# A change to a kernel

A Trainium2 kernel in Tile. Each change is traced through the code before it is run; then its result is given, and at the end why.

## The kernel

This version passes the check below. Parts that the changes do not touch are left out, as marked.

~~~python
import math
from contextlib import ExitStack
import concourse.bass as bass
import concourse.tile as tile
from concourse import mybir
from concourse.bass import ts
from concourse.masks import make_identity
from concourse._compat import with_exitstack
FP = mybir.dt.float32
I32 = mybir.dt.int32
AF = mybir.ActivationFunctionType
ALU = mybir.AluOpType
AX = mybir.AxisListType
PSUM = bass.MemoryType.PSUM
P = 128
EPS = 1e-5
L2_EPS = 1e-12
HEADS = 16
# ... lines 19 to 37 left out
):
    nc = tc.nc
    B, N, D = x.shape
    DC = D // P
    T = B * N
    NT = T // P
# ... lines 44 to 46 left out
    QB = 512
    QT = QB // P
    NBLK = T // QB
    NJ = N // P
    PAIR = 2
    E = router.shape[1]
    I2 = w1.shape[2]
    I = I2 // 2
    FC = E * I // P
    IR = I - P
    TOP = 2
    SETS = ((0, (NBLK - 1) * QT), ((NBLK - 1) * QT, NT))
    FULL = -((E * (P - 1) - TOP * SETS[0][1] * P) // P)
    ONES = TOP * SETS[0][1] + E
    ALL = (TOP * NT * P + E * (P - 1)) // P
    PARTS = 3
    xt = x.rearrange("b (t p) d -> p (b t) d", p=P)
    ot = out.rearrange("b (t p) d -> p (b t) d", p=P)
    const = ctx.enter_context(tc.tile_pool(name="const", bufs=1))
    keep = ctx.enter_context(tc.tile_pool(name="keep", bufs=1))
    xs = keep.tile([P, NT, D], FP, name="xs")
    WEIGHT, TO, BATCH, ROW = D, D + 1, D + 2, D + 4
    rows = keep.tile([P, NT, ROW], FP, name="rows")
    hT = rows[:, :, :D].rearrange("p t (c q) -> p t c q", q=P)
    chosen = keep.tile([P, NT, TOP, E], FP, name="chosen")
    share = keep.tile([P, NT], FP, name="share")
    place = keep.tile([P, NT, TOP], FP, name="place")
    place_i = keep.tile([P, NT, TOP], I32, name="place_i")
    second_to = keep.tile([P, NT], I32, name="second_to")
    at_w1 = keep.tile([P, ALL], I32, name="at_w1")
    at_w2 = keep.tile([P, ALL], I32, name="at_w2")
    wkv_sb = const.tile([P, DC, 2 * DH], FP, name="wkv_sb")
    wq_sb = const.tile([P, DC, HID], FP, tag="wq", name="wq_sb")
    wout_sb = const.tile([P, HEADS, D], FP, name="wout_sb")
    rt_sb = const.tile([P, DC, E], FP, name="rt_sb")
    cT_sb = const.tile([P, DC, B], FP, name="cT_sb")
    gn_col = const.tile([P, DC], FP, name="gn_col")
# ... lines 84 to 88 left out
    for t in range(QT):
        nc.sync.dma_start(out=xs[:, t, :], in_=xt[:, t, :])
# ... lines 91 to 93 left out
    for t in range(QT, TPB):
        nc.sync.dma_start(out=xs[:, t, :], in_=xt[:, t, :])
    nc.sync.dma_start(out=wq_sb[:, :, QB:], in_=wq_in[:, :, QB:])
    nc.sync.dma_start(out=wmod_sb[:, :, 2 * D :], in_=wmod_in[:, :, 2 * D :])
    nc.sync.dma_start(out=xs[:, TPB:, :], in_=xt[:, TPB:, :])
    nc.sync.dma_start(out=wout_sb, in_=wout.rearrange("(h p) n -> p h n", p=P))
    nc.sync.dma_start(out=rt_sb, in_=router.rearrange("(c p) e -> p c e", p=P))
    ident = const.tile([P, P], FP, name="ident")
    make_identity(nc, ident)
    ones = const.tile([P, P], FP, name="ones")
    nc.vector.memset(ones, 1.0)
    before = const.tile([P, P], FP, name="before")
    nc.gpsimd.affine_select(
# ... lines 107 to 117 stand in the diff
    gb = const.tile([P, B, D], FP, name="gb")
    one_cb = const.tile([P, D], FP, name="one_cb")
    sb = const.tile([P, D], FP, name="sb")
    latest = {}
    def rsqrt(out, src, scale, add):
        nc.gpsimd.tensor_scalar(out, src, scale, add, ALU.mult, ALU.add)
        latest["pool"] = nc.gpsimd.tensor_tensor(
            out, out, minus_half[:, : out.shape[1]], ALU.pow
        ).ins
    def statistics(pool, rows, n, name):
        mv = pool.tile([P, QT, 2], FP, tag="mv", name=f"mv_{name}")[:, :n, :]
        for i, row in enumerate(rows):
            st = pool.tile([P, 6], FP, tag="st", name=f"st_{name}_{i}")
# ... lines 131 to 135 left out
    dram = ctx.enter_context(tc.tile_pool(name="dram", bufs=1, space=bass.MemoryType.DRAM))
    sorted_x = dram.tile([ALL * P, ROW], FP, name="sorted_x")
    results = dram.tile([(TOP * NT + ALL) * P, D], FP, name="results")
    class Scattered:
        def __init__(self, name):
            self.name, self.all = name, []
        def alone(self, ins, reason, keep=()):
            tc.declare_no_dep(ins, group=self.name, keep=keep, reason=reason)
            tc.add_to_no_dep_group(self.name, ins)
        def add(self, ins):
            self.alone(ins.ins, "each writes rows of its own")
            self.all.append(ins.ins)
        def read(self, ins, n):
            assert n <= len(self.all)
            self.alone(ins.ins, "the others write other rows", self.all[:n])
            for s in self.all[:n]:
                tc.add_manual_dep(
                    ins.ins,
                    s.name,
                    mybir.DependencyInfo(mybir.DependencyClass.Sync, mybir.DependencyReason.DATA),
                    reason="reads what they wrote",
# ... lines 157 to 163 stand in the diff
        work = attn.enter_context(tc.tile_pool(name="work", bufs=2))
        small = attn.enter_context(tc.tile_pool(name="small", bufs=4))
        ps_s = attn.enter_context(tc.tile_pool(name="ps_s", bufs=3, space=PSUM))
        ps_o = attn.enter_context(tc.tile_pool(name="ps_o", bufs=2, space=PSUM))
        ps_m = attn.enter_context(tc.tile_pool(name="ps_m", bufs=3, space=PSUM))
        gout_bc = work.tile([P, QT, D], FP, tag="proj", name="gout_bc", bufs=1)[:, 0, :]
        nc.sync.dma_start(out=gout_bc, in_=g_out.partition_broadcast(P))
        sc = small.tile([P, DC, B], FP, tag="sc", name="sc", bufs=1)
        nc.scalar.activation(sc, cT_sb, AF.Silu)
        scb = work.tile([P, DC, B, P], FP, tag="scb", name="scb", bufs=1)
        nc.vector.tensor_copy(scb, sc.unsqueeze(3).to_broadcast([P, DC, B, P]))
        def mod_row(b, lo, n, name):
            ps = ps_m.tile([P, 2 * D], FP, tag="mm", name=f"{name}_{b}")
            for c in range(DC):
                nc.tensor.matmul(
                    ps[:, :n],
# ... lines 180 to 184 left out
            return ps
        def modulate_in(b):
            ps = mod_row(b, 0, 2 * D, "s_c")
            nc.vector.tensor_scalar(one_ca[:, b, :], ps[:, D:], 1.0, None, ALU.add)
            nc.scalar.copy(sa[:, b, :], ps[:, :D])
        def gate(dst, b, lo, name):
            ps = mod_row(b, lo, D, name)
            g = work.tile([P, D], FP, tag="h", name=f"g_{name}{b}")
            nc.vector.tensor_copy(g, ps[:, :D])
            mag = work.tile([P, D], FP, tag="z", name=f"mag_{name}{b}")
            nc.vector.scalar_tensor_tensor(mag, g, -1.0, g, ALU.mult, ALU.max)
            nc.vector.tensor_scalar(mag, mag, 0.25, None, ALU.max)
            nc.vector.tensor_scalar(g, g, 0.0, 2.0, ALU.is_ge, ALU.mult)
            nc.vector.scalar_tensor_tensor(dst, g, -1.0, mag, ALU.add, ALU.mult)
        def gate_a(b):
            gate(gg[:, b, :], b, 2 * D, "ga")
            nc.vector.tensor_tensor(gg[:, b, :], gg[:, b, :], gout_bc, ALU.mult)
        def gate_b(b):
            gate(gb[:, b, :], b, 5 * D, "gb")
        def modulate_moe(b):
            ps = mod_row(b, 3 * D, 2 * D, "s_b")
            nc.vector.tensor_scalar(one_cb, ps[:, D:], 1.0, None, ALU.add)
            nc.scalar.copy(sb, ps[:, :D])
        def tables():
# ... lines 209 to 214 stand in the diff
                nc.vector.tensor_copy(rows[:, :, TO].bitcast(I32), second_to)
                nc.vector.tensor_scalar(second_to, second_to, 1, None, ALU.add)
                for b in range(B):
                    nc.vector.memset(rows[:, b * TPB : (b + 1) * TPB, BATCH:], float(b))
        def clear_sorted():
            zero = work.tile([P, ROW], FP, tag="h", name="zero")
            nc.vector.memset(zero, 0.0)
            by_tile = sorted_x.rearrange("(m p) d -> p m d", p=P)
            nc.sync.dma_start(out=by_tile, in_=zero.unsqueeze(1).to_broadcast([P, ALL, ROW]))
            nobody = work.tile([P, ALL, 1], I32, tag="z", name="nobody")
            nc.gpsimd.iota(nobody, [[P, ALL]], base=TOP * NT * P, channel_multiplier=1)
            with nc.allow_non_contiguous_dma(reason="one number of each row"):
                nc.sync.dma_start(out=by_tile[:, :, TO : TO + 1].bitcast(I32), in_=nobody)
        w1_at = []
        def load_w1():
            w1_sb = keep.tile([P, E, DC, I2], FP, tag="w1", name="w1_sb")
# ... lines 231 to 233 left out
            w1_at.append(w1_sb)
        def load_w2():
            w2s = const.tile([P, E, 2, D], FP, tag="wq", name="w2s")
# ... lines 237 to 240 left out
            w1_at.append(w2s)
        kT = big.tile([P, T], FP, name="kT")
        vs = big.tile([P, NT, DH], FP, name="vs")
        def normalised(src, n, scale, name):
            return scaled(src, n, lengths(src, n, scale, name), name)
        def lengths(src, n, scale, name):
            sq = work.tile([P, n, DH], FP, tag="sq", name=f"sq_{name}", bufs=1)
            rn = small.tile([P, n], FP, tag="rn", name=f"rn_{name}")
            nc.scalar.activation(sq, src, AF.Square)
            nc.vector.tensor_reduce(rn, sq, AX.X, ALU.add)
            rsqrt(rn, rn, 1.0 / ROOT_SCALE**2, L2_EPS / (scale * ROOT_SCALE) ** 2)
            return rn
        def scaled(src, n, rn, name):
            vn = work.tile([P, n, DH], FP, tag=f"vn{n}", name=f"vn_{name}")
            latest["multiplied"] = nc.vector.tensor_tensor(
                vn, src, rn.unsqueeze(2).to_broadcast([P, n, DH]), ALU.mult
            ).ins
            return vn
        z_of, kn_of = {}, {}
        def norm_in(t, h, mv, rs, i):
            b = t // TPB
            nc.vector.scalar_tensor_tensor(
                h, xs[:, t, :], mv[:, i, 0:1], one_ca[:, b, :], ALU.subtract, ALU.mult
            )
            nc.vector.scalar_tensor_tensor(
                h, h, rs[:, i : i + 1], sa[:, b, :], ALU.mult, ALU.add
            )
        def norm_again(t, h, mv, rs, i):
            z = work.tile([P, D], FP, tag="z", name=f"z_{t}")
            nc.vector.tensor_scalar(
                z, h, mv[:, i, 0:1], rs[:, i : i + 1], ALU.subtract, ALU.mult
            )
            z_of[t] = z
        def transposed(t, both):
            z = z_of.pop(t)
# ... lines 276 to 278 left out
            for c in range(DC):
                if both and c:
                    nc.vector.tensor_scalar(
                        hT[:, t, c, :], tp[:, c, :], gn_col[:, c : c + 1], None, ALU.mult
# ... lines 283 to 300 left out
        def key_lengths(tiles, kvs):
            rn = small.tile([P, QT], FP, tag="rn", name=f"rnk_{tiles[0]}")[:, : len(tiles)]
            for i, kv in enumerate(kvs):
                sq = work.tile([P, HG, DH], FP, tag="sq", name=f"sqk_{tiles[i]}", bufs=1)
# ... lines 305 to 307 left out
        def normalised_keys(tiles, kvs, rn):
            for i, kv in enumerate(kvs):
                kn = work.tile([P, DH], FP, tag="vn1", name=f"vnk_{tiles[i]}")
                nc.vector.tensor_scalar(kn, kv[:, 0, :], rn[:, i : i + 1], None, ALU.mult)
                kn_of[tiles[i]] = kn
        def prep_norm(t):
            mv, rs = statistics(small, [xs[:, t, :]], 1, f"p{t}")
# ... lines 315 to 323 left out
        def prep_key(t):
            kp = ps_m.tile([P, P], FP, tag="mm", name=f"kp_{t}")
            nc.tensor.transpose(kp, kn_of.pop(t), ident)
            nc.scalar.copy(kT[:, ts(t, P)], kp)
        HG = QB // DH
        NG = HEADS // HG
        CW = P // HG
        class Queries:
# ... lines 332 to 336 left out
            def make(self, pool=ps_m, tag="mm"):
                g, i = self.units.pop(0)
# ... lines 339 to 348 left out
            def turn(self, only_act=False):
                g, i, qn = self.made.pop(0)
                tp = ps_m.tile([P, HG, P], FP, tag="mm", name=f"qp_{self.blk}_{i}_{g}")
                for j in range(HG):
                    nc.tensor.transpose(tp[:, j, :], qn[:, j, :], ident)
                if i == 0:
                    self.group(g)
                dst = self.groups[g][:, :, ts(i, P)]
                if i % 2 and not only_act:
                    nc.vector.tensor_copy(dst, tp)
                else:
                    nc.scalar.copy(dst, tp)
# ... lines 361 to 366 left out
        def attention(blk, q, steps, besides):
            b = blk * QB // N
            sums, outs, probs = {}, {}, {}
# ... lines 370 to 378 left out
            def gather(h, j):
                p = probs.pop((h, j))
                if j == 0:
                    outs[h] = ps_o.tile([P, QB], FP, tag="o", name=f"o_{blk}_{h}")
                    sums[h] = work.tile(
# ... lines 384 to 389 left out
                if j:
                    first = probs.pop(h) if j == 1 else sums[h]
# ... lines 392 to 394 left out
            def close(h0):
# ... lines 396 to 408 left out
                for i in range(HG):
                    wide = work.tile(
                        [P, QB], FP, tag="wide", name=f"wide_{blk}_{h0 + i}", bufs=HG
                    )
                    nc.sync.dma_start(out=wide, in_=spread[i, :].partition_broadcast(P))
                    nc.vector.tensor_tensor(
                        q.head(h0 + i), q.head(h0 + i), wide, ALU.mult
# ... lines 416 to 419 left out
            for n, (h, j) in enumerate(steps):
                for f in besides.pop(n, ()):
# ... lines 422 to 427 left out
            assert not besides
            return lambda: close(HEADS - HG)
        def project(blk, q, last, o, between):
            def done(i, g):
                for f in between.get((i, g), ()):
                    f()
            def heads(ps, i, lo, hi):
                for h in range(lo, hi):
                    nc.tensor.matmul(
                        ps,
# ... lines 438 to 442 left out
            first = HEADS - HG
            ps = [ps_m.tile([P, D], FP, tag="mm", name=f"pr_{blk}_{i}") for i in range(2)]
            heads(ps[0], 0, 0, 3)
            last()
            heads(ps[0], 0, 3, first)
            heads(ps[1], 1, 0, first)
            for i in range(2):
                heads(ps[i], i, first, HEADS)
                nc.scalar.copy(o[:, i, :], ps[i])
                done(i, NG - 1)
            for i in range(2, QT):
                ps = ps_m.tile([P, D], FP, tag="mm", name=f"pr_{blk}_{i}")
                for g in range(NG):
                    heads(ps, i, g * HG, (g + 1) * HG)
                    if g == NG - 1:
                        nc.scalar.copy(o[:, i, :], ps)
                    done(i, g)
        class Settle:
            def __init__(self, blk):
                self.blk = blk
                self.o = work.tile([P, QT, D], FP, tag="proj", name=f"proj_{blk}", bufs=1)
                self.of_o, self.of_x, self.rT = [None] * QT, [None] * QT, [None] * QT
                self.ls = keep.tile([P, QT, E], FP, tag="ls", name=f"ls_{blk}")
# ... lines 466 to 468 left out
            def moments(self, rows, i0, name):
                n = len(rows)
                mv, rs = statistics(self.small, rows, n, f"{name}{self.blk}_{i0}")
# ... lines 472 to 474 left out
            def residual(self, i0, i1):
                blk, o = self.blk, self.o
                b = blk * QB // N
                t0 = blk * QT
                for i in range(i0, i1):
                    nc.vector.tensor_scalar(
                        o[:, i, :], o[:, i, :], *self.of_o[i], ALU.subtract, ALU.mult
                    )
                    nc.vector.tensor_tensor(o[:, i, :], o[:, i, :], gg[:, b, :], ALU.mult)
                at = xs[:, t0 + i0 : t0 + i1, :]
                nc.vector.tensor_tensor(at, at, o[:, i0:i1, :], ALU.add)
            def norms(self, i0, i1):
                t0 = self.blk * QT
                self.of_x[i0:i1] = self.moments([xs[:, t0 + i, :] for i in range(i0, i1)], i0, "x")
# ... lines 489 to 492 left out
            def turn(self, i):
                t = self.blk * QT + i
                row = rows[:, t, :D]
                mean, rs = self.of_x[i]
                nc.vector.scalar_tensor_tensor(
                    row, xs[:, t, :], mean, one_cb, ALU.subtract, ALU.mult
                )
                nc.vector.scalar_tensor_tensor(row, row, rs, sb, ALU.mult, ALU.add)
                tp = self.psum.tile([P, DC, P], FP, tag=self.tag, name=f"tp2_{t}")
                for c in range(DC):
                    nc.tensor.transpose(tp[:, c, :], row[:, ts(c, P)], ident)
                self.rT[i] = self.wide.tile([P, DC, P], FP, tag="h", name=f"rT_{t}")
                nc.scalar.copy(self.rT[i], tp)
            def logits(self, i):
                rT = self.rT[i]
                lg = self.psum.tile([P, E], FP, tag=self.tag, name=f"lg_{self.blk}_{i}")
                for c in range(DC):
                    nc.tensor.matmul(
                        lg, rT[:, c, :], rt_sb[:, c, :], start=(c == 0), stop=(c == DC - 1)
                    )
                nc.vector.tensor_copy(self.ls[:, i, :], lg)
            def weights(self):
                blk, ls = self.blk, self.ls
                t0 = blk * QT
                def wide(a):
                    return a.unsqueeze(2).to_broadcast([P, QT, E])
                def largest(k):
                    m = self.small.tile([P, QT], FP, tag="m", name=f"m_{blk}_{k}")
                    at = chosen[:, t0 : t0 + QT, k, :]
                    nc.vector.tensor_reduce(m, ls, AX.X, ALU.max)
                    nc.vector.tensor_tensor(at, ls, wide(m), ALU.is_equal)
                    nc.vector.tensor_tensor(
                        at, at, rank.unsqueeze(1).to_broadcast([P, QT, E]), ALU.mult
                    )
                    r = self.small.tile([P, QT], FP, tag="r", name=f"r_{blk}_{k}")
                    nc.vector.tensor_reduce(r, at, AX.X, ALU.max)
                    nc.vector.tensor_tensor(at, at, wide(r), ALU.is_equal)
                    return m, at
# ... lines 531 to 536 stand in the diff
                nc.vector.tensor_scalar(p1, e2, 1.0, None, ALU.add)
                nc.vector.reciprocal(p1, p1)
                nc.vector.tensor_tensor(e2, e2, p1, ALU.mult)
        filled = keep.tile([P, E], FP, name="filled")
        nc.vector.memset(filled, 0.0)
        full = keep.tile([P, E], FP, name="full")
        end = keep.tile([P, PARTS, E], FP, name="end")
        limit = keep.tile([P, E], FP, name="limit")
        below = keep.tile([P, E], FP, name="below")
        above = keep.tile([P, E], FP, name="above")
        def count(blk, work, psum, tag):
            t0 = blk * QT
            n = QT * TOP
            pairs = chosen[:, t0 : t0 + QT].rearrange("p t k e -> p (t k) e")
            ps = psum.tile([P, 2, n, E], FP, tag=tag, name=f"count_{blk}")
            for i, m in enumerate((before, ones)):
                nc.tensor.matmul(
                    ps[:, i].rearrange("p n e -> p (n e)"),
                    m,
                    pairs.rearrange("p n e -> p (n e)"),
# ... lines 557 to 586 stand in the diff
            pairs = chosen[:, t0:t1].rearrange("p t k e -> p (t k) e")
            number = place[:, t0:t1].rearrange("p t k -> p (t k)")
            def of_expert(table, name):
                each = work.tile([P, n, E], FP, tag="h", name=f"each_{name}_{i}")
                nc.vector.tensor_tensor(
                    each, pairs, table.unsqueeze(1).to_broadcast([P, n, E]), ALU.mult
                )
                out = work.tile([P, n], FP, tag="z", name=f"{name}_{i}")
                nc.vector.tensor_reduce(out, each, AX.X, ALU.add)
# ... lines 596 to 608 stand in the diff
            nc.vector.tensor_tensor(
                past,
                counts[:, m0:m1].unsqueeze(2).to_broadcast([P, n, k]),
                end[:, :parts].rearrange("p a e -> p (a e)").unsqueeze(1).to_broadcast([P, n, k]),
                ALU.is_ge,
            )
            owner = work.tile([P, n], FP, tag="z", name=f"owner_{m0}")
            nc.vector.tensor_reduce(owner, past, AX.X, ALU.add)
            nc.vector.tensor_scalar(owner, owner, float(k - 1), None, ALU.min)
            part = work.tile([P, n], FP, tag="h", name=f"part_{m0}")
            for a in range(1, parts):
                nc.vector.tensor_scalar(
                    part, owner, float(E), -float(E), ALU.is_ge, ALU.mult
                )
# ... lines 623 to 633 stand in the diff
            nc.vector.tensor_tensor(
                end[:, 1], end[:, 1], end[:, 0, E - 1 : E].to_broadcast([P, E]), ALU.add
            )
            nc.vector.tensor_scalar(limit, full, float(P), None, ALU.mult)
            nc.vector.tensor_tensor(below, end[:, 0], full, ALU.subtract)
# ... lines 639 to 665 stand in the diff
                out_offset=bass.IndirectOffsetOnAxis(ap=to, axis=0),
                in_=rows[:, t, :],
                in_offset=None,
            )
            into_x.add(ins)
        def scatter_some(k, t, n):
            to = work.tile([P, HG, DH], I32, tag="sq", name=f"to_{k}_{t}", bufs=1)[:, 0, :n]
            nc.vector.tensor_copy(to, place_i[:, t : t + n, k])
            for i in range(n):
                scatter(to[:, i : i + 1], t + i)
        def choose_second(t0, t1):
            nc.gpsimd.tensor_copy(rows[:, t0:t1, WEIGHT], share[:, t0:t1])
            nc.gpsimd.tensor_copy(rows[:, t0:t1, TO].bitcast(I32), second_to[:, t0:t1])
        def warm(n, name):
            ps = ps_m.tile([P, QB], FP, tag="mm", name=f"warm_{name}")
            for _ in range(n):
                nc.tensor.matmul(
                    ps.rearrange("p (a b) -> p a b", b=P),
                    ones,
                    ones.unsqueeze(1).to_broadcast([P, QB // P, P]),
# ... lines 686 to 690 left out
        def some_queries(tiles, h0):
            u = ps_s.tile([P, PAIR, PAIR, DH], FP, tag="s", name=f"q_{tiles[0]}_{h0}")
            for i, t in enumerate(tiles):
                for c in range(DC):
                    nc.tensor.matmul(
                        u[:, i].rearrange("p h d -> p (h d)"),
                        hT[:, t, c, :],
                        wq_sb[:, c, h0 * DH : (h0 + PAIR) * DH],
# ... lines 699 to 702 left out
        def turn_some(tiles, h0, vn):
            tp = ps_m.tile([P, PAIR, PAIR, P], FP, tag="mm", name=f"qp_{tiles[0]}_{h0}")
            for h in range(PAIR):
                for i in range(PAIR):
                    nc.tensor.transpose(tp[:, h, i, :], vn[:, i * PAIR + h, :], ident)
            dst = q.groups[0][:, h0 : h0 + PAIR, tiles[0] * P : (tiles[0] + PAIR) * P]
            nc.scalar.copy(dst.rearrange("p h (i k) -> p h i k", k=P), tp)
        low, high = [list(range(t, t + PAIR)) for t in range(0, QT, PAIR)]
        def first_norm(tiles, mv, rs):
            both = work.tile([P, QB], FP, tag="p", name=f"h_{tiles[0]}", bufs=4)
            hs = [both[:, ts(i, D)] for i in range(PAIR)]
            for i, t in enumerate(tiles):
                norm_in(t, hs[i], mv, rs, i)
            return hs
        def second_norm(tiles, hs, mv, rs):
            for i, t in enumerate(tiles):
                norm_again(t, hs[i], mv, rs, i)
        middle, last = [list(range(t, t + PAIR)) for t in range(QT, TPB, PAIR)]
# ... lines 721 to 726 left out
        with tc.manual_schedule(engines=engines):
            warm(3, "a")
            x_low = statistics(small, [xs[:, t, :] for t in low], PAIR, "p_low")
            x_high = statistics(small, [xs[:, t, :] for t in high], PAIR, "p_high")
            modulate_in(0)
            none = small.tile([P, 1], FP, name="none", bufs=1)
            nc.scalar.activation(none, ones[:, 0:1], AF.Exp)
            warm(7, "b")
            h_low = first_norm(low, *x_low)
            n_low = statistics(small, h_low, PAIR, "n_low")
            h_high = first_norm(high, *x_high)
            second_norm(low, h_low, *n_low)
            n_high = statistics(small, h_high, PAIR, "n_high")
# ... lines 740 to 746 left out
            x_mid = statistics(small, [xs[:, t, :] for t in middle], PAIR, "p_mid")
# ... lines 748 to 759 left out
            both = work.tile([P, QB], FP, tag="p", name="h_mid", bufs=4)
            h_mid = [both[:, ts(i, D)] for i in range(PAIR)]
# ... lines 762 to 766 left out
            q_more = some_queries(low, PAIR)
            n_mid = statistics(small, h_mid, PAIR, "n_mid")
# ... lines 769 to 777 left out
        def norms_of_last():
            with tc.issue_after(anchor):
                x_last = statistics(small, [xs[:, t, :] for t in last], PAIR, "p_last")
                h_last = []
                for i, t in enumerate(last):
                    h = work.tile([P, D], FP, tag="h", name=f"h_{t}")
                    norm_in(t, h, *x_last, i)
                    h_last.append(h)
                n_last = statistics(small, h_last, PAIR, "n_last")
                second_norm(last, h_last, *n_last)
        def on_tensor(f, *a):
            with tc.issue_after(latest["tensor"]):
                f(*a)
        def turn_rows(tiles):
            for t in tiles:
                transposed(t, False)
        def keys_of(tiles):
            kvs = [key_value(t, ps_m, "mm") for t in tiles]
            for t, kv in zip(tiles, kvs):
                value(t, kv)
            normalised_keys(tiles, kvs, key_lengths(tiles, kvs))
        def turn_keys(tiles):
            for t in tiles:
                prep_key(t)
        def finish_low():
            turn_some(low, PAIR, normalised(q_more, HG, SCALE, "q_more"))
        def make_rest():
            made["rest"] = normalised(some_queries(high, PAIR), HG, SCALE, "q_rest")
        def turn_rest():
            turn_some(high, PAIR, made["rest"])
        FIRST = ((0, NJ // 2), (NJ // 2, NJ // 2 + PAIR), (NJ // 2 + PAIR, NJ))
        settle = None
        for blk in range(NBLK):
# ... lines 811 to 816 left out
            def at(h, j, f, *a):
                besides[h * NJ + j].append(lambda: f(*a))
            after = Queries(blk + 1) if blk + 1 < NBLK else None
            for h in range(HEADS):
                src = q if h < HEADS - HG else after
                if src is not None:
                    late = (11, 8, 5, 1)[h] if not blk and h < HG else 0
                    at(h, late, src.make)
                    at(h, late + 4, src.turn)
            if settle is not None:
                for i in range(QT):
# ... lines 828 to 833 stand in the diff
                at(0, 0, on_tensor, turn_rows, middle)
                at(0, 1, on_tensor, keys_of, middle)
                at(0, 3, finish_low)
                at(0, 5, on_tensor, turn_keys, middle)
                at(0, 5, on_tensor, turn_rows, last)
                at(0, 6, on_tensor, keys_of, last)
                at(1, 2, on_tensor, turn_keys, last)
# ... lines 841 to 853 left out
            if blk == NBLK - 1:
                at(QT + 2, 2, place_first, work)
                times = [(k, t) for k in range(TOP) for t in range(0, SETS[0][1], 3)]
                for n, (k, t) in enumerate(times):
                    if k and not t:
                        at(QT + 3 + n, 2, choose_second, *SETS[0])
                    at(QT + 3 + n, 3, scatter_some, k, t, 3)
                at(HEADS - HG + 1, 0, load_w2)
            for t in range(TPB, NT):
# ... lines 863 to 868 left out
            settle = Settle(blk)
            between = {}
            if after is None:
                between = {
                    (1, NG - 1): [lambda: settle.all_norms(0, 2)],
                    (2, NG - 1): [lambda: settle.all_norms(2, 3)],
                    (3, 1): [lambda: settle.turn(0)],
                    (3, 2): [lambda: settle.logits(0), lambda: settle.turn(1)],
                    (3, 3): [lambda: settle.logits(1)],
                }
            project(blk, q, last, settle.o, between)
            if after is not None:
                settle.all_norms(0, QT)
            q = after
        w1_sb, w2s = w1_at
    with ExitStack() as moe:
        NEXT = 5
        me = moe.enter_context(tc.tile_pool(name="me", bufs=1))
        mg = moe.enter_context(tc.tile_pool(name="mg", bufs=3))
# ... lines 888 to 894 stand in the diff
        TURNS = 3
        acts = [mg.tile([P, 2 * P], FP, name=f"sact_{i}", bufs=1) for i in range(TURNS)]
        for a in acts:
            nc.gpsimd.memset(a[:, I:], 0.0)
        w1_flat = w1_sb.rearrange("p e c i -> p (e c i)")
        w2_flat = w2s.rearrange("p e c d -> p (e c d)")
        last = (E - 1) * DC * I2
# ... lines 902 to 904 left out
        class Sorted:
            def __init__(self, m):
                self.m = m
                if m < EARLY + NEXT:
                    pool = mx if m < EARLY else me
# ... lines 910 to 913 left out
                into_x.read(load, TOP * (SETS[0][1] if m < FULL else NT))
            def turn(self):
                m = self.m
                tp = ps_t.tile([P, DC, P], FP, tag="t", name=f"xp_{m}")
                for c in range(DC):
                    nc.tensor.transpose(tp[:, c, :], self.x[:, ts(c, P)], ident)
                self.xT = mg.tile([P, DC, P], FP, tag="xT", name=f"xT_{m}")
                nc.scalar.copy(self.xT, tp)
            def up(self):
                m = self.m
                at = nc.values_load(
# ... lines 925 to 928 left out
                    skip_runtime_bounds_check_because="the expert's number is clamped",
# ... lines 930 to 939 left out
                g = mg.tile([P, I], FP, tag="g", name=f"sg_{m}")
                nc.scalar.activation(g, u[:, :I], AF.Silu)
                self.act = acts[m % TURNS]
                nc.vector.tensor_tensor(self.act[:, :I], g, u[:, I:], ALU.mult)
            def turn_back(self):
                m = self.m
                tp = ps_t.tile([P, 2, P], FP, tag="t", name=f"ap_{m}")
                for c in range(2):
                    nc.tensor.transpose(tp[:, c, :], self.act[:, ts(c, P)], ident)
                self.actT = mg.tile([P, 2, P], FP, tag="sactT", name=f"sactT_{m}")
                nc.scalar.copy(self.actT, tp)
            def down(self):
                m = self.m
                at = nc.values_load(
                    at_w2[0:1, m : m + 1],
                    engines=[mybir.EngineType.PE],
                    min_val=0,
                    max_val=(E - 1) * 2 * D,
                    skip_runtime_bounds_check_because="the expert's number is clamped",
                )
                y = ps_y.tile([P, D], FP, tag="y", name=f"sy_{m}")
                for c in range(2):
                    nc.tensor.matmul(
                        y,
                        self.actT[:, c, :],
                        w2_flat[:, c * D :][:, bass.ds(at, D)],
                        start=(c == 0),
                        stop=(c == 1),
                    )
                ysb = mg.tile([P, D], FP, tag="ysb", name=f"ysb_{m}", bufs=5)
                self.evicted = nc.vector.scalar_tensor_tensor(
                    ysb, y, self.x[:, WEIGHT : WEIGHT + 1], self.gate, ALU.mult, ALU.mult
                )
                ins = nc.gpsimd.indirect_dma_start(
                    out=results,
                    out_offset=bass.IndirectOffsetOnAxis(
                        ap=self.x[:, TO : TO + 1].bitcast(I32), axis=0
                    ),
                    in_=ysb,
                    in_offset=None,
                )
                self.scattered = ins.ins
                into_results.add(ins)
            def gates(self):
                if self.m >= ONES:
                    self.gate = gb[:, B - 1, :]
                    return
                self.gate = mg.tile([P, D], FP, tag="gate", name=f"gate_{self.m}")
                nc.vector.scalar_tensor_tensor(
                    self.gate, gb_more, self.x[:, BATCH : BATCH + 1], gb[:, 0, :],
                    ALU.mult, ALU.add,
                )
        def fetch(t):
            y = row_buffer(f"y_{t}").rearrange("p (k d) -> p k d", k=TOP)
            load = nc.sync.dma_start(
                out=y,
                in_=results[TOP * t * P : TOP * (t + 1) * P, :].rearrange(
                    "(p k) d -> p k d", k=TOP
                ),
# ... lines 999 to 1025 stand in the diff
            for f in late.get(m, ()):
                f()
            if m < ALL:
# ... lines 1029 to 1059 stand in the diff
    import concourse.bacc as bacc
    from concourse.bass_utils import run_bass_kernel_spmd
    w2 = np.asarray(inputs["L0_ffn_w2"])
    laid = [
        ("x", inputs["L0_attn_x"]),
        ("g_norm", inputs["L0_attn_g_norm"]),
        ("wq", inputs["L0_attn_Wq"]),
        ("wkv", inputs["L0_attn_Wkv"]),
# ... lines 1068 to 1077 left out
    for name, a in laid:
        a = np.ascontiguousarray(a)
        arrays[f"in_{name}_dram"] = a
        args.append(
# ... lines 1082 to 1086 left out
    args.append(
# ... lines 1088 to 1095 left out
~~~

## The check

Each version is built for the chip and then run in the instruction-level simulator with its race detector on. The run must end, and the outputs must be finite and agree with the reference within bounds. A version can fail by a data race, a semaphore race, a deadlock, NaN or inf, wrong values, a read of memory that it has not written, or a refusal by the build. The simulator fills memory that was never written with NaN and refuses most reads of bytes that still belong to an earlier tile. Tile gives a tile its slot at its first write; tiles of one tag take their slots in the order in which the code first writes them, while other ready work may be reordered; a deadlock over slots is found when the kernel is built. The race detector takes semaphore waits and drains, with what follows from them, as order. Queue order serves between TensorE's matmuls and transposes, except in the row-tile case below; on another engine it does not order a compute instruction's write after an earlier compute instruction's read, whatever the distance. It also counts as data races, when nothing orders them, two engines on one PSUM bank and 32-partition quadrant, reads included; two matmuls from different row tiles of one tiling mode into one bank and quadrant; and two Pool instructions in which different Q7 cores both read or both write the same 16 partitions, the cores being counted from each operand's start partition. A wait on an engine's compute instruction covers its earlier compute instructions. Most reads of SBUF or PSUM bytes last written under another tensor's name are refused, padding included.

## Change 1, to the kernel above

~~~diff
--- before.py
+++ after.py
@@ -107,11 +107,17 @@
         before, ones, [[1, P]], ALU.is_gt, 0.0, base=0, channel_multiplier=-1
     )
     counts = const.tile([P, ALL], FP, name="counts")
+    in_rows = const.tile([P, NT], FP, name="in_rows")
     minus_half = const.tile([P, QT], FP, name="minus_half")
     nc.vector.memset(minus_half, -0.5)
     euler = const.tile([P, QT], FP, name="euler")
     nc.vector.memset(euler, math.e)
     rank = const.tile([P, E], FP, name="rank")
+    upto = const.tile([P, E, E], FP, name="upto")
+    nc.gpsimd.affine_select(
+        upto, ones[:, : E * E].rearrange("p (e f) -> p e f", f=E), [[1, E], [-1, E]], ALU.is_ge, 0.0,
+        base=0, channel_multiplier=0,
+    )
     one_ca = const.tile([P, B, D], FP, name="one_ca")
     sa = const.tile([P, B, D], FP, name="sa")
     gg = const.tile([P, B, D], FP, name="gg")
@@ -157,7 +163,7 @@
                 )
     into_x = Scattered("into_x")
     into_results = Scattered("into_results")
-    EARLY = 3
+    EARLY = 2
     mx = ctx.enter_context(tc.tile_pool(name="mx", bufs=1))
     with ExitStack() as attn:
         big = attn.enter_context(tc.tile_pool(name="big", bufs=1))
@@ -209,6 +215,7 @@
             with tc.issue_after(latest["pool"]), tc.issue_after(latest["vector"]):
                 nc.gpsimd.iota(at_w1, [[1, ALL]], base=0, channel_multiplier=0)
                 nc.vector.tensor_copy(counts, at_w1)
+                nc.vector.tensor_scalar(in_rows, counts[:, :NT], float(P), None, ALU.mult)
                 for e in range(E):
                     nc.vector.memset(rank[:, e : e + 1], float(E - e))
                 nc.gpsimd.iota(second_to, [[TOP * P, NT]], base=0, channel_multiplier=TOP)
@@ -531,6 +538,9 @@
                 m1, at1 = largest(0)
                 nc.vector.scalar_tensor_tensor(ls, at1, FAR, ls, ALU.mult, ALU.add)
                 m2, at2 = largest(1)
+                self.largest = m1, m2
+            def shares(self):
+                t0, (m1, m2) = self.blk * QT, self.largest
                 p1, e2 = rows[:, t0 : t0 + QT, WEIGHT], share[:, t0 : t0 + QT]
                 nc.vector.tensor_tensor(e2, m2, m1, ALU.subtract)
                 nc.gpsimd.tensor_tensor(e2, euler, e2, ALU.pow)
@@ -557,30 +567,37 @@
                     start=True,
                     stop=True,
                 )
+            sums = [
+                work.tile([P, n + 1, E], FP, tag="runs", name=f"runs_{blk}_{i}") for i in range(2)
+            ]
+            nc.vector.tensor_copy(sums[0][:, 0], filled)
+            nc.vector.tensor_copy(sums[0][:, 1:], ps[:, 1])
+            by = 1
+            while by <= n:
+                old, new = sums
+                nc.vector.tensor_tensor(new[:, by:], old[:, by:], old[:, : n + 1 - by], ALU.add)
+                nc.vector.tensor_copy(new[:, :by], old[:, :by])
+                sums, by = [new, old], 2 * by
             own = work.tile([P, n, E], FP, tag="z", name=f"own_{blk}")
-            for i in range(n):
-                nc.vector.tensor_tensor(own[:, i], ps[:, 0, i], filled, ALU.add)
-                nc.vector.tensor_tensor(filled, filled, ps[:, 1, i], ALU.add)
+            nc.vector.tensor_tensor(own, ps[:, 0], sums[0][:, :n], ALU.add)
+            nc.vector.tensor_copy(filled, sums[0][:, n])
             nc.vector.tensor_tensor(own, own, pairs, ALU.mult)
             nc.vector.tensor_reduce(
                 place[:, t0 : t0 + QT].rearrange("p t k -> p (t k)"), own, AX.X, ALU.add
             )
         def tiles_of(out, work, op, first, n):
             over = work.tile([P, E, n], FP, tag="z", name=f"over_{first}")
-            nc.vector.tensor_scalar(
-                over, counts[:, first : first + n].unsqueeze(1).to_broadcast([P, E, n]),
-                float(P), None, ALU.mult,
-            )
             nc.vector.tensor_tensor(
-                over, filled.unsqueeze(2).to_broadcast([P, E, n]), over, op
+                over,
+                filled.unsqueeze(2).to_broadcast([P, E, n]),
+                in_rows[:, first : first + n].unsqueeze(1).to_broadcast([P, E, n]),
+                op,
             )
             nc.vector.tensor_reduce(out, over, AX.X, ALU.add)
-        def summed(end, n):
-            nc.vector.tensor_copy(end[:, 0:1], n[:, 0:1])
-            for e in range(1, E):
-                nc.vector.tensor_tensor(
-                    end[:, e : e + 1], end[:, e - 1 : e], n[:, e : e + 1], ALU.add
-                )
+        def summed(end, n, work, name):
+            part = work.tile([P, E, E], FP, tag="z", name=f"part_{name}")
+            nc.vector.tensor_tensor(part, upto, n.unsqueeze(1).to_broadcast([P, E, E]), ALU.mult)
+            nc.vector.tensor_reduce(end, part, AX.X, ALU.add)
         def places(i, work):
             t0, t1 = SETS[i]
             n = (t1 - t0) * TOP
@@ -596,13 +613,13 @@
                 return out
             beyond = of_expert(limit, "limit")
             nc.vector.tensor_tensor(beyond, number, beyond, ALU.is_ge)
+            first = of_expert(below, "below")
+            nc.vector.tensor_tensor(first, first, number, ALU.add)
             more = of_expert(above, "above")
             nc.vector.tensor_tensor(beyond, beyond, more, ALU.mult)
-            nc.vector.tensor_tensor(number, number, beyond, ALU.add)
-            first = of_expert(below, "below")
-            nc.vector.tensor_tensor(
-                place_i[:, t0:t1].rearrange("p t k -> p (t k)"), number, first, ALU.add
-            )
+            return nc.vector.tensor_tensor(
+                place_i[:, t0:t1].rearrange("p t k -> p (t k)"), first, beyond, ALU.add
+            ).ins
         def experts(m0, m1, parts, work, tag):
             n, k = m1 - m0, parts * E
             past = work.tile([P, n, k], FP, tag=tag, name=f"past_{m0}")
@@ -623,11 +640,9 @@
                 nc.vector.tensor_tensor(owner, owner, part, ALU.add)
             nc.vector.tensor_scalar(at_w1[:, m0:m1], owner, float(DC * I2), None, ALU.mult)
             nc.vector.tensor_scalar(at_w2[:, m0:m1], owner, float(2 * D), None, ALU.mult)
-        def in_rows(table):
-            nc.vector.tensor_scalar(table, table, float(P), None, ALU.mult)
         def place_first(work):
             tiles_of(full, work, ALU.is_ge, 1, SETS[0][1])
-            summed(end[:, 0], full)
+            summed(end[:, 0], full, work, "full")
             nc.vector.tensor_scalar(
                 end[:, 1], rank, -1.0, float(E + 1), ALU.mult, ALU.add
             )
@@ -639,27 +654,30 @@
             nc.vector.tensor_scalar(above, end[:, 1], -1.0, None, ALU.add)
             nc.vector.tensor_tensor(above, above, end[:, 0], ALU.subtract)
             for table in (below, above):
-                in_rows(table)
+                nc.vector.tensor_scalar(table, table, float(P), None, ALU.mult)
             places(0, work)
             experts(0, FULL, 1, work, "h")
+        def limits_of_second():
+            nc.vector.tensor_scalar(full, full, 1.0, None, ALU.add)
+            nc.vector.tensor_scalar(limit, full, float(P), None, ALU.mult)
+            nc.vector.tensor_tensor(below, end[:, 1], full, ALU.subtract)
+            nc.vector.tensor_scalar(below, below, float(P), None, ALU.mult)
         def place_second(work):
             more = end[:, 2]
-            tiles_of(limit, work, ALU.is_gt, 0, NT)
-            nc.vector.tensor_scalar(full, full, 1.0, None, ALU.add)
-            nc.vector.tensor_tensor(limit, limit, full, ALU.subtract)
-            nc.vector.tensor_scalar(limit, limit, 0.0, None, ALU.max)
-            summed(more, limit)
+            needs = work.tile([P, E], FP, tag="needs", name="needs")
+            tiles_of(needs, work, ALU.is_gt, 0, NT)
+            nc.vector.tensor_tensor(needs, needs, full, ALU.subtract)
+            nc.vector.tensor_scalar(needs, needs, 0.0, None, ALU.max)
+            summed(more, needs, work, "more")
             nc.vector.tensor_tensor(
                 more, more, end[:, 1, E - 1 : E].to_broadcast([P, E]), ALU.add
             )
-            nc.vector.tensor_tensor(below, end[:, 1], full, ALU.subtract)
-            nc.vector.tensor_tensor(above, more, limit, ALU.subtract)
+            nc.vector.tensor_tensor(above, more, needs, ALU.subtract)
             nc.vector.tensor_tensor(above, above, end[:, 1], ALU.subtract)
-            nc.vector.tensor_scalar(limit, full, float(P), None, ALU.mult)
-            for table in (below, above):
-                in_rows(table)
-            places(1, work)
-            experts(FULL, ALL, PARTS, work, "past")
+            nc.vector.tensor_scalar(above, above, float(P), None, ALU.mult)
+            placed = places(1, work)
+            with tc.issue_after(placed):
+                experts(FULL, ALL, PARTS, work, "past")
         def scatter(to, t):
             ins = nc.gpsimd.indirect_dma_start(
                 out=sorted_x,
@@ -828,6 +846,7 @@
                     at(1 + i, 2, settle.turn, i)
                     at(1 + i, 3, settle.logits, i)
                 at(1 + QT, 2, settle.weights)
+                at(1 + QT, 2, settle.shares)
                 at(1 + QT, 4, count, blk - 1, work, ps_m, "mm")
             if blk == 0:
                 at(0, 0, norms_of_last)
@@ -888,7 +907,6 @@
         ms = moe.enter_context(tc.tile_pool(name="ms", bufs=2))
         RING = 18
         mr = moe.enter_context(tc.tile_pool(name="mr", bufs=RING))
-        my = moe.enter_context(tc.tile_pool(name="my", bufs=4))
         ps_u = moe.enter_context(tc.tile_pool(name="ps_u", bufs=3, space=PSUM))
         ps_t = moe.enter_context(tc.tile_pool(name="ps_t", bufs=3, space=PSUM))
         ps_y = moe.enter_context(tc.tile_pool(name="ps_y", bufs=2, space=PSUM))
@@ -999,27 +1017,30 @@
             )
             into_results.read(load, ONES if t < SETS[0][1] else ALL)
             return y
-        def combine(t, y):
-            res = my.tile([P, D], FP, tag="res", name=f"res_{t}")
-            nc.vector.tensor_tensor(res, y[:, 0, :], y[:, 1, :], ALU.add)
-            nc.vector.tensor_tensor(res, res, xs[:, t, :], ALU.add)
-            nc.sync.dma_start(out=ot[:, t, :], in_=res)
+        def combine(t, y, queue):
+            sum_ = y[:, 0, :]
+            nc.vector.tensor_tensor(sum_, sum_, y[:, 1, :], ALU.add)
+            nc.vector.tensor_tensor(sum_, sum_, xs[:, t, :], ALU.add)
+            queue.dma_start(out=ot[:, t, :], in_=sum_)
         settle.pools(mg, ms, ps_t, "t")
         gb_more = mg.tile([P, D], FP, name="gb_more", bufs=1)
         nc.vector.tensor_tensor(gb_more, gb[:, 1, :], gb[:, 0, :], ALU.subtract)
         tiles = []
         fetched, have = [], 0
-        LAG = 4
+        back = done = 0
         late = {
             0: [lambda: settle.all_norms(QT - 1, QT)],
             1: [lambda: settle.turn(QT - 2)],
             2: [lambda: settle.logits(QT - 2)],
-            5: [lambda: settle.turn(QT - 1)],
-            6: [lambda: settle.logits(QT - 1), settle.weights],
-            8: [lambda: count(NBLK - 1, mg, ps_t, "t"), lambda: place_second(mg)],
+            3: [limits_of_second],
+            4: [lambda: settle.turn(QT - 1)],
+            5: [lambda: settle.logits(QT - 1), settle.weights],
+            6: [settle.shares],
+            7: [lambda: count(NBLK - 1, mg, ps_t, "t"), lambda: place_second(mg)],
         }
-        SCATTERS = 9
-        for m in range(ALL + LAG):
+        SCATTERS = 8
+        LATER = 99
+        for m in range(ALL + 4):
             there = ALL if m >= SCATTERS + TOP else FULL
             while len(tiles) < min(m + 1 + PRE, there):
                 tiles.append(Sorted(len(tiles)))
@@ -1029,31 +1050,31 @@
                 tiles[m].turn()
             if 0 <= m - 1 < ALL:
                 tiles[m - 1].up()
-            if 0 <= m - 3 < ALL:
-                tiles[m - 3].gates()
-                tiles[m - 3].turn_back()
-            if m >= LAG:
-                tiles[m - LAG].down()
+            sooner = m >= LATER
+            while back < min(m - 2 + sooner, ALL):
+                tiles[back].gates()
+                tiles[back].turn_back()
+                back += 1
+            while done < min(m - 3 + sooner, ALL):
+                tiles[done].down()
+                done += 1
             if SCATTERS <= m < SCATTERS + TOP:
                 k = m - SCATTERS
-                with tc.issue_after(tiles[m - LAG].scattered):
+                with tc.issue_after(tiles[done - 1].scattered):
                     if k:
                         choose_second(*SETS[1])
                     for t in range(*SETS[1]):
                         scatter(place_i[:, t, k : k + 1], t)
-            n = (m - (ONES + LAG - 1)) * 2
-            for t in range(have, max(have, min(n, SETS[0][1]))):
-                fetched.append((m, t, fetch(t)))
+            for t in range(have, min(max(have, 2 * (done - ONES)), SETS[0][1])):
+                fetched.append((t, fetch(t)))
                 have = t + 1
-            while fetched and fetched[0][0] <= m - 2:
-                with tc.issue_after(tiles[m - LAG].evicted.ins):
-                    combine(*fetched.pop(0)[1:])
-        assert have == SETS[0][1]
-        for _, t, y in fetched:
-            combine(t, y)
-        fetched = [(t, fetch(t)) for t in range(*SETS[1])]
-        for t, y in fetched:
-            combine(t, y)
+        assert have == SETS[0][1] and done == ALL
+        for i, (t, y) in enumerate(fetched):
+            behind = tiles[min(ALL - 3 + i // 2, ALL - 1)].evicted.ins
+            with tc.issue_after(behind):
+                combine(t, y, nc.sync if i < PAIR * 2 else nc.scalar)
+        for t, y in [(t, fetch(t)) for t in range(*SETS[1])]:
+            combine(t, y, nc.sync)
 _OUT = ((2, 1024, 256), "float32")
 def kernel(**inputs):
     import numpy as np
~~~

### Trace

1. Hunks, in order.
- Constants: `in_rows` [P, NT] and `upto` [P, E, E] in `const`, written by a vector op and a Pool `affine_select`.
- `EARLY` 3 → 2, moving one `Sorted` load from pool `mx` to the others.
- `tables`: writes `in_rows` from `counts`.
- `weights` splits into `weights` and `shares`; `m1, m2` live until `shares`.
- `count`: doubling prefix sum through two `work` tiles of tag "runs", instead of a serial update of `filled`.
- `tiles_of` reads `in_rows`. `summed` uses a "z" tile and `upto`.
- `places`: `first` (tag "z") is made before `more` (tag "z"), and the additions are regrouped.
- The function `in_rows` goes. `limits_of_second` appears. `place_second` uses a "needs" tile and `issue_after(placed)`.
- MoE: pool `my` goes. `combine` works in place in `y`. The schedule moves one step earlier, with counters `back` and `done`. Combines move behind the loop.

2. Sizes. The output is (2, 1024, 256), so B=2, N=1024, D=256, T=2048, NT=16, NBLK=4, QT=4 and SETS=((0,12),(12,16)). E is in an unseen input. With E=8, FULL=17, ONES=32 and ALL=39. The slot counts in step 6 do not depend on E.

3. `upto`. The condition is `e - f >= 0`, so row e keeps f ≤ e. `ones[:, : E * E]` is 64 of 128 columns. `ones` is memset before it and Tile tracks that dependency. `part[e, f] = upto[e, f] * n[f]` reduced over f gives the inclusive sum, as the old serial `summed` did. `in_rows[:, first : first + n]` uses columns 1..12 and 0..15 of 16, all written in `tables` from `counts`, which comes from an iota. Values are 128·i, as before. Closed.

4. `count`. n = 8, and the tiles hold 9 rows. Row 0 is `filled`; rows 1..8 are the per-pair totals. Passes by = 1, 2, 4, 8: the last adds `old[:, 8:9]` and `old[:, :1]`, both one row, and copies rows 0..7. Each pass writes all rows of `new` and reads only `old`, so there is no overlap in place. After four passes row i is `filled` plus totals 0..i-1. `own` takes rows 0..7 and `filled` takes row 8, equal to the old loop. Only one tensor input, `ps[:, 0]`, is in PSUM, which satisfies the Trainium skill's PSUM page rule of at most one PSUM tensor input for a VectorE instruction. Two "runs" tiles fit bufs=2.

5. `shares`. Does holding `m1` and `m2` starve tag "m"? `small` in attention has 4 bufs and `ms` has 2. Exactly two "m" tiles are made per block, and `shares` reads both before the next block's. Of what `weights` and `shares` write, `count` reads only `chosen`. Closed.

6. `places(0, work)`, called by `place_first`, scheduled with `at(QT + 2, 2, place_first, work)`. The pool is `work = attn.enter_context(tc.tile_pool(name="work", bufs=2))`. Inside `of_expert`, the result is `out = work.tile([P, n], FP, tag="z", name=f"{name}_{i}")` with no bufs of its own, so tag "z" has two slots.
Old order: `beyond` takes slot A; `more` takes slot B; `beyond *= more` and `number += beyond` end the use of both; then `first` takes a freed slot. At most two were live.
New order:
 - `beyond = of_expert(limit, "limit")`: slot A.
 - `tensor_tensor(beyond, number, beyond, ALU.is_ge)`: A still needed.
 - `first = of_expert(below, "below")`: slot B, then `first += number`.
 - `more = of_expert(above, "above")`: a third "z" tile. Its first write, the `tensor_reduce`, needs A or B released.
Who releases A? The last access of `beyond` is the final `tensor_tensor(place_i..., first, beyond, ALU.add)`, and before that `tensor_tensor(beyond, beyond, more, ALU.mult)`, which reads `more`. Who releases B? That same final add, which needs the product. So `more` waits for a slot that is freed only by instructions waiting for `more`.

7. Can anything widen the tag? Every printed "z" tile in this pool (`mag`, `nobody`, `z_{t}`, `own`, `over`, `owner`, `part`) carries no `bufs`. The printed tiles that override the pool do so explicitly ("sq" bufs=1, "p" bufs=4, "wide" bufs=HG). Could reordering help? Tiles of a tag are first written in code order, and the cycle runs through data dependencies, so no reordering breaks it. Tag "h" for `each` is not held: each is dead after its reduce. The cycle stands, and it is found when the kernel is built.

8. `places(1, mg)`. `mg` has bufs=3, so `beyond`, `first` and `more` fit there once earlier "z" tiles are released: `own`, `over` and `part_more` are each dead by then. That call is fine; only the first set fails.

9. `limits_of_second` and `place_second`. `full += 1`, `limit = full * P`, `below = (end1 - full) * P` equal the old values, and run at m=3, after `place_first` has used the earlier tables. `needs = max(tiles - full, 0)` sees the incremented `full`, as before. `above = (more - needs - end1) * P` matches. The regrouped sum in `places` is below + number + beyond·above, small integers exact in fp32.

10. MoE schedule. `LATER = 99` never applies as m reaches 42. `done` after step m is m-3, so at m=8 `tiles[done - 1]` is tile 4, the old m-LAG. At m=42, done=39, so the assert holds. Fetches start at m=36 with done=33, above the 32 that `ONES` needs, and `have` reaches 12 at m=41. Loads beyond FULL start at m=10, after both scatters, so 32 are recorded.

11. Ring. Is the late combine a slot cycle? If `row_buffer` serves the sorted tiles from 7 on, y0..y11 are uses 32..43 of 18 slots and need tiles 21..32 finished; at their fetches down() has passed those. y12..y15 need tiles 33..36, also finished. `row_buffer`'s body is left out, but nothing printed closes a cycle there. The in-place `sum_` is read by its store under the tile's own name, and Tile orders it.

12. Weighing. Arithmetic, schedule and ring show no printed fault. The certain fault is step 6: three tiles of tag "z" live at once in a two-slot pool, a cycle independent of timing or data. It is met at build, before any simulated instruction. Forecast: the build reports a slot deadlock at the first write of `above_0`.

Verdict before the run: it deadlocks (chance of passing: 4 in 100).

### Result

The version deadlocked.

~~~text
DeadlockException: Deadlock detected!
Tile w2s_6014 (needed by I-6015, InstMemset from kernel.py::245) is waiting for a slot of tag 'wq' of pool 'const' (bufs=1); all of that tag's slots are held by wq_sb_71.
Tile above_0_5463 (needed by I-5464, InstTensorReduce from kernel.py::612) is waiting for a slot of tag 'z' of pool 'work' (bufs=2); all of that tag's slots are held by below_0_5458, limit_0_5453.
If the tiles on a line above must be live at the same time, raise bufs= for their tag or give some of them another tag.
  line 1113, in kernel: with tile.TileContext(nc) as tc:
~~~

## Trying a fix

Step 6 found it: `below_0_5458` and `limit_0_5453` fill tag 'z' of 'work' (bufs=2) while `above_0_5463` waits. The `w2s_6014` line is likely downstream, the last query makes still needing `wq_sb_71`. Accumulating into `number` frees `below` without another slot.

~~~diff
--- before.py
+++ after.py
@@ -615,9 +615,9 @@
             nc.vector.tensor_tensor(beyond, number, beyond, ALU.is_ge)
             first = of_expert(below, "below")
-            nc.vector.tensor_tensor(first, first, number, ALU.add)
+            nc.vector.tensor_tensor(number, number, first, ALU.add)
             more = of_expert(above, "above")
             nc.vector.tensor_tensor(beyond, beyond, more, ALU.mult)
             return nc.vector.tensor_tensor(
-                place_i[:, t0:t1].rearrange("p t k -> p (t k)"), first, beyond, ALU.add
+                place_i[:, t0:t1].rearrange("p t k -> p (t k)"), number, beyond, ALU.add
             ).ins
         def experts(m0, m1, parts, work, tag):
~~~

The comparison reads `number` before the addition changes it, and that addition is the last use of `first`. Then `above` can take its slot while `beyond` keeps the other, so two are live. The sum stays below plus number plus the product, and no bytes are added. What remains is a fault hidden behind the deadlock: the reordered MoE loop with its left-out ring code. Chance of passing: 85 in 100.

The patched version passed the check.

The run confirms that ending `first` in `number` removes the slot deadlock, and that the rest of the change passes together with it; no hunk was tested alone, and the patched version was not run on a chip. The patch cures the fault for the check. It keeps the new order of the three tables and gives up only the sum held in `first`, since `number` is overwritten again. The reading of the 'wq' line rests on left-out lines.

## Why change 1 failed

The deciding rule is that a tile takes its slot at its first write and holds it until its last access. It comes from the check's description and the message. Before the change, `first` was made only after `beyond` and `more` had been used up in `number`, so at most two 'z' tiles were live at a time. That order protected these lines.

On a chip. The build stops while the instructions are being ordered, so no program exists and nothing reaches a chip.

The trace in hindsight. Step 6 decided it, and step 7 rightly held that reordering cannot break the cycle. Steps 3 to 5 and 8 to 10 agree with the patched version, which passed with the prefix sum, the tables and the MoE schedule in place.

E=8 was an assumption, and step 11 rested on the left-out body of `row_buffer`; the pass shows no fault there but does not prove those counts. The trace did not foresee the 'wq' line, which was gone once the 'z' cycle was cured.

To carry over. When a change moves the first write of one tile ahead of the last use of another of the same tag, or makes that last use later, count the tiles live at each first write against `bufs`, for every pool the helper is called with. Here `mg` had three slots and `work` only two.
